# A change to a kernel

A Trainium2 kernel in raw Bass. Each change is traced through the code before it is run; then its result is given, and at the end why.

## The inputs

The reference program's inputs, by name, type and shape:

~~~text
x: float32 [16, 128, 128]
ctx_1024: float32 [16, 128, 128]
g_xattn: float32 [2]
g_ffn: float32 [2]
L0_xattn_w_q: float32 [128, 128]
L0_xattn_b_q: float32 [128]
L0_xattn_w_k: float32 [128, 128]
L0_xattn_b_k: float32 [128]
L0_xattn_w_v: float32 [128, 128]
L0_xattn_b_v: float32 [128]
L0_xattn_w_o: float32 [128, 128]
L0_xattn_b_o: float32 [128]
L0_ffn_gate_w: float32 [128, 64]
L0_ffn_shared_gate_w: float32 [128, 1]
L0_ffn_shared_gate_up_w: float32 [128, 512]
L0_ffn_shared_down_w: float32 [256, 128]
L0_ffn_expert_gate_up_w: float32 [64, 128, 128]
L0_ffn_expert_down_w: float32 [64, 64, 128]
L1_xattn_Wq: float32 [128, 128]
L1_xattn_bq: float32 [128]
L1_xattn_Wk: float32 [128, 128]
L1_xattn_bk: float32 [128]
L1_xattn_Wv: float32 [128, 128]
L1_xattn_bv: float32 [128]
L1_xattn_Wo: float32 [128, 128]
L1_xattn_bo: float32 [128]
L1_ffn_W: float32 [128, 128]
L1_ffn_b: float32 [128]
L1_ffn_V_r: float32 [128, 32]
L1_ffn_C: float32 [128, 32]
~~~

## The kernel

This version passes the check below. Parts that the changes do not touch are left out, as marked.

~~~python
from contextlib import ExitStack
import numpy as np
import concourse.bass as bass
from concourse import mybir
F32 = mybir.dt.float32
F16 = mybir.dt.float16
BF16 = mybir.dt.bfloat16
I32 = mybir.dt.int32
ALU = mybir.AluOpType
ACT = mybir.ActivationFunctionType
AXX = mybir.AxisListType.X
P = 128
NB = 16
D = 128
T = NB * P
HEADS, DH = 16, 8
G = 4
J = 4
SCALE = float(DH) ** -0.5
EXPERTS, TOPK, CAP = 64, 8, 64
# ... lines 21 to 23 left out
EG = 16
NG = EXPERTS // EG
DIG = 8
CH = NG * DIG
# ... lines 28 to 35 stand in the diff
    c[:, C_ID:C_ID + P] = np.eye(P)
# ... lines 37 to 50 stand in the diff
            return es.enter_context(nc.sbuf_tensor(name, shape, dt))
        def sem(name):
            return es.enter_context(nc.semaphore(name))
        bank = [es.enter_context(nc.psum_tensor(f"bank{i}", [P, 512], F32)) for i in range(8)]
        table = nc.dram_tensor("token_table", (T + 1, ROW), F32).ap()
# ... lines 56 to 75 stand in the diff
        negid_b = sb("negid_b", [P, P], BF16)
        tri_b = sb("tri_b", [P, P], BF16)
        ones_d = sb("ones_d", [P, G, 32])
        ident = CON[:, C_ID:C_ID + P]
# ... lines 80 to 87 stand in the diff
        KS = sb("KS", [P, 2, G, P], F16)
        VM = sb("VM", [P, 2, G, D])
        VM_p = VM[:, :, :, :].rearrange("p b g d -> p b (g d)")
        VM_blocks = [bass.AP(v.tensor, v.offset, [v.ap[0], [32, J], [D + DH, G], [1, DH]]) for v in (VM_p[:, 0, :], VM_p[:, 1, :])]
        NM = sb("NM", [P, G, J], BF16)
        E = STORE_B[:, :].rearrange("p (g n) -> p g n", g=G)
        RD = sb("RD", [P, D])
        CN = sb("CN", [P, 2, D])
        STATS = sb("STATS", [P, 2, 6])
        MV = sb("MV", [P, NB, 2])
        MV_now = sb("MV_now", [P, 2])
        RS3 = sb("RS3", [P, NB, 1])
        RS = RS3[:, :, 0]
        VE = sb("VE", [P, NB])
        NW = sb("NW", [P, 2, NB])
        TB = sb("TB", [P, NB, ROW])
        XNT = sb("XNT", [P, T])
        GW = sb("GW", [P, EXPERTS + 1])
        SGU = sb("SGU", [P, 2 * FS])
        SD = sb("SD", [P, 2, D])
        EGU = sb("EGU", [P, EXPERTS, 2 * FE])
        ED = sb("ED", [P, EXPERTS // 2, D])
        ROUTE = sb("ROUTE", [P, 4, NB, EXPERTS])
        LG = ROUTE[:, 0, :, :]
        LM = sb("LM", [P, NB, EXPERTS])
        MASK = sb("MASK", [P, NB, EXPERTS], BF16)
        POS = ROUTE[:, 1, :, :]
# ... lines 115 to 117 left out
        TOP = sb("TOP", [P, NB, 8])
        SUMS = sb("SUMS", [P, NB])
        SG = sb("SG", [P, NB])
        HOT = BIG[:, :].bitcast(F16).rearrange("p (w n e s) -> p w n e s", w=2, n=NB, s=DIG)
        GA = BIG[:, :].rearrange("p (c r) -> p c r", r=ROW)
# ... lines 123 to 135 left out
        HS = STORE_B[:, 1024:2048].rearrange("p (c n) -> p c n", c=2)
# ... lines 137 to 141 left out
        FWT = sb("FWT", [P, D])
        FVC = sb("FVC", [32, 2, D])
        zrow = sb("zrow", [1, ROW])
# ... lines 145 to 159 stand in the diff
        aggr_done, rs_step, rs_ready = sem("aggr_done"), sem("rs_step"), sem("rs_ready")
        zero_set, zero_st = sem("zero_set"), sem("zero_st")
        m_xn, m_tr, m_xt = sem("m_xn"), sem("m_tr"), sem("m_xt")
        m_lg, m_lgc, m_sub, m_exp, m_step, m_mask = (sem(n) for n in ("m_lg", "m_lgc", "m_sub", "m_exp", "m_step", "m_mask"))
        m_sg = sem("m_sg")
        m_pos, m_hot, m_ids, m_idx = sem("m_pos"), sem("m_hot"), sem("m_ids"), sem("m_idx")
        m_tab, m_tabw = sem("m_tab"), sem("m_tabw")
        g_in = [sem(f"g_in{g}") for g in range(NG)]
        g_tr, g_xt, g_up, g_tanh, g_h1, g_act, g_dn, g_yt, g_bk, g_ys, g_wd, g_own = (
            sem(n) for n in ("g_tr", "g_xt", "g_up", "g_tanh", "g_h1", "g_act", "g_dn", "g_yt", "g_bk", "g_ys", "g_wd", "g_own"))
        y_st = sem("y_st")
        h_mm, h_tanh, h_h1, h_act, h_dn, h_sh, h_x = (sem(n) for n in ("h_mm", "h_tanh", "h_h1", "h_act", "h_dn", "h_sh", "h_x"))
        p_in = [sem(f"p_in{i}") for i in range(4)]
        p_sum, p_x, p_st, p_mv = sem("p_sum"), sem("p_x"), sem("p_st"), sem("p_mv")
        f_w, f_wf, f_xn, f_tr, f_xt, f_mm, f_x = (sem(n) for n in ("f_w", "f_wf", "f_xn", "f_tr", "f_xt", "f_mm", "f_x"))
        f_st = [sem("f_st0"), sem("f_st1")]
        x_v = x.rearrange("(n p) d -> p n d", p=P)
        ctx_v = ctx.rearrange("(n p) d -> n p d", p=P)
# ... lines 178 to 180 left out
        def wait(eng, semaphore, value):
            if isinstance(value, int) and value <= 0:
                return
            eng.wait_ge(semaphore, value)
        def over_batches(eng, layer, step):
            def pair(i, last):
                for p in range(2):
                    step(i, p, NB * layer + 2 * i + p, last)
            pair(0, False)
            with eng.Fori(1, NB // 2 - 1) as i:
                pair(i, False)
            pair(NB // 2 - 1, True)
        block = es.enter_context(nc.Block())
# ... lines 194 to 200 stand in the diff
                b = i * 2 + p
                sp.dma_start(CXB[:, p, :], ctx_v[b, :, :]).then_inc(cx_in[p], 16)
            for p in range(2):
# ... lines 204 to 212 stand in the diff
            sp.dma_start(EGU[:, :, :], egu.rearrange("e h f -> h e f")).then_inc(ld_moe, 16)
            sp.dma_start(ED[:, :, :], edown.rearrange("(k u) i h -> (u i) k h", u=2)).then_inc(ld_moe, 16)
            sp.wait_ge(zero_set, 2)
            for n in range(4):
                sp.dma_start(parts_z[:, n * 4096:(n + 1) * 4096], ZERO).then_inc(zero_st, 16)
            sp.dma_start(table[0:1, :], zrow[:, :]).then_inc(zero_st, 16)
            with sp.Fori(1, NB // 2) as i:
                for p in range(2):
                    ctx_tile(i, p, i * 2 + p, False)
            sp.wait_ge(m_tab, 1)
            sp.dma_start(table[1:T + 1, :].rearrange("(n p) r -> p n r", p=P), TB[:, :, :]).then_inc(m_tabw, 16)
            for p in range(2):
                ctx_tile(0, p, NB + p, False)
            sp.wait_ge(y_st, 16 * CH)
            for n in range(NB):
                wait(sp, p_sum, n - 3)
                sp.dma_start(PART[:, n % 4, :], parts_v[n, :, :]).then_inc(p_in[n % 4], 16)
            with sp.Fori(1, NB // 2) as i:
                for p in range(2):
                    ctx_tile(i, p, i * 2 + (NB + p), False)
            for m in range(4):
                sp.wait_ge(f_x, m + 1)
                sp.dma_start(out_v[m], OT[:, m % 2, :, :]).then_inc(f_st[m % 2], 16)
            for s in f_st:
                sp.wait_ge(s, 32)
# ... lines 238 to 252 stand in the diff
            for g in range(NG):
                pool.wait_ge(m_idx, 1)
                for s in range(DIG):
# ... lines 256 to 264 left out
                                            YS[:, c, :], None, bounds_check=T * TOPK - 1,
                                            oob_is_err=False).then_inc(y_st, 16)
# ... lines 267 to 308 stand in the diff
                                   start=True, stop=True)
                mm.then_inc(max_mm, 1)
            def scores(p, g, B):
                wait(pe, exp_done, B * 4 + (g - 1))
                t = bank[2 + g % 2]
                pe.matmul(t[:, :], KS[:, p, g, :], QM[:, p, g, :, :], start=True, stop=False)
                wait(pe, max_got, B * 4 + (g + 1))
                for j in range(J):
                    mm = pe.matmul(t[:, j * P:(j + 1) * P], NM[:, g, j:j + 1].to_broadcast([P, P]), negid_b[:, :],
                                   start=False, stop=(j == J - 1))
                mm.then_inc(score_mm, 1)
            def weighted(p, g, B):
                if g == 0:
                    wait(pe, ctx_done, B - 1)
                    wait(pe, v_done, B + 1)
                wait(pe, exp_done, B * 4 + (g + 1))
                acc = bank[5 + p]
                for j in range(J):
                    pe.matmul(acc[32 * j:32 * j + 32, 0:P], VM[:, p, g, 32 * j:32 * j + 32],
                              E[:, g, j * P:(j + 1) * P], start=(g == 0), stop=(g == G - 1), skip_group_check=True)
                for j in range(J):
                    mm = pe.matmul(acc[32 * j:32 * j + 32, P:2 * P], ones_d[:, g, :], E[:, g, j * P:(j + 1) * P],
                                   start=False, stop=(g == G - 1), skip_group_check=True)
                mm.then_inc(pv_mm, 1)
# ... lines 333 to 358 stand in the diff
                def step(i, p, B, last):
                    q = 1 - p
                    end = last and p == 1
                    first = isinstance(i, int) and i == 0 and p == 0
                    for g in range(G):
                        if g < 2:
                            max_pass(p, g + 2, B)
                        elif not end:
# ... lines 367 to 369 left out
                        elif not end:
                            scores(q, 0, B + 1)
                        if g > 0:
# ... lines 373 to 388 stand in the diff
                                o_project(layer, q, B - 1, x_done, B - 1)
                        if layer == 0 and first and g == 0:
                            pe.wait_ge(bias_set, 3)
                over_batches(pe, layer, step)
                weighted(1, G - 1, B0 + NB - 1)
                o_project(layer, 1, B0 + NB - 1, x_done, B0 + NB - 1)
            attention(0)
            for m in range(4):
                pe.wait_ge(m_xn, m + 1)
                pe.wait_ge(x_done, NB)
                for n in range(4):
                    mm = pe.transpose(bank[m][:, n * P:(n + 1) * P], TB[:, 4 * m + n, 0:D], ident)
                mm.then_inc(m_tr, 1)
            pe.wait_ge(ld_moe, 80)
            for m in range(4):
                pe.wait_ge(m_xt, m + 1)
                for n in range(4):
                    t = 4 * m + n
                    mm = pe.matmul(bank[4 + m][:, n * 65:(n + 1) * 65], XNT[:, t * P:(t + 1) * P], GW[:, :],
                                   start=True, stop=True)
                mm.then_inc(m_lg, 1)
# ... lines 410 to 418 left out
            def shared_down(m):
# ... lines 420 to 422 left out
                for n in range(4):
                    for c in range(2):
                        mm = pe.matmul(bank[4][:, n * P:(n + 1) * P], HS[:, c, n * P:(n + 1) * P], SD[:, c, :],
# ... lines 426 to 429 left out
            for h in range(2):
                pe.matmul(bank[6 + h][:, :], tri_b[:, :], MASK[:, 8 * h:8 * h + 8, :], start=True, stop=False)
                for t in range(8 * h + 7):
                    lo = max(8 * h, t + 1)
                    n = 8 * h + 8 - lo
                    mm = pe.matmul(bank[6 + h][:, (lo - 8 * h) * 64:512], ones_b[:, :],
# ... lines 436 to 438 left out
            for t in range(NB):
                pe.wait_ge(m_hot, t + 1)
                for g in range(NG):
                    mm = pe.matmul(bank[5][:, g * P:(g + 1) * P], HOT[:, 0, t, EG * g:EG * g + EG, :],
# ... lines 443 to 448 left out
            def expert_in(g):
                pe.wait_ge(g_in[g], 16 * DIG)
                for h in range(2):
# ... lines 452 to 455 left out
                    for s in range(4):
                        mm = pe.transpose(bank[h][:, s * P:(s + 1) * P], GA[:, g * DIG + 4 * h + s, 0:D], ident)
                    mm.then_inc(g_tr, 1)
            def expert_up(g):
# ... lines 460 to 462 left out
                for k in range(EG // 2):
                    for w in range(2):
                        for u in range(2):
                            e = 2 * k + u
                            mm = pe.matmul(bank[2 + w][64 * u:64 * u + 64, k * CAP:(k + 1) * CAP],
# ... lines 468 to 470 left out
            def expert_down(g):
# ... lines 472 to 477 left out
                for u in range(2):
                    o = bank[4 + u][:, :].rearrange("p (s k a) -> p s k a", s=DIG, k=EG // 2)
                    for k in range(EG // 2):
                        mm = pe.matmul(o[:, :, k, :], ED[64 * u:64 * u + 64, g * (EG // 2) + k, :],
# ... lines 482 to 484 left out
            def expert_back(g):
                pe.wait_ge(g_yt, g + 1)
                for h in range(2):
# ... lines 488 to 491 left out
                    for s in range(4):
                        mm = pe.transpose(bank[6 + h][:, s * P:(s + 1) * P],
                                          YT[:, 4 * h + s, :, :, :].rearrange("p k u a -> p (k u a)"), ident)
                    mm.then_inc(g_bk, 1)
# ... lines 496 to 503 left out
            for m in range(4):
# ... lines 505 to 507 left out
                pe.wait_ge(x_done, 2 * NB)
                for n in range(4):
                    mm = pe.transpose(bank[m % 2][:, n * P:(n + 1) * P], TB[:, 4 * m + n, 0:D], ident)
                mm.then_inc(f_tr, 1)
                pe.wait_ge(f_xt, m + 1)
                if m >= 2:
                    pe.wait_ge(f_x, m - 1)
                for n in range(4):
# ... lines 516 to 560 stand in the diff
                act.activation(E[:, g, :], bank[2 + g % 2][:, :], ACT.Exp, scale=SCALE).then_inc(exp_done, 1)
# ... lines 562 to 590 stand in the diff
                act.wait_ge(m_tr, m + 1)
                act.activation(XNT[:, m * 512:(m + 1) * 512], bank[m][:, :], ACT.Copy).then_inc(m_xt, 1)
            act.wait_ge(m_sub, 1)
            act.activation(LM[:, :, :], LM[:, :, :], ACT.Exp).then_inc(m_exp, 1)
            act.activation(SG[:, :], SG[:, :], ACT.Tanh, scale=0.5).then_inc(m_exp, 1)
            for m in range(4):
                for c in range(2):
# ... lines 598 to 600 left out
                    act.activation(TS_[:, c, :], bank[c][:, :], ACT.Tanh, scale=0.5).then_inc(h_tanh, 1)
            for g in range(NG):
                for h in range(2):
# ... lines 604 to 606 left out
                    act.activation(XG[:, g % 2, 4 * h:4 * h + 4, :], bank[h][:, :].rearrange("p (s n) -> p s n", s=4),
                                   ACT.Copy).then_inc(g_xt, 1)
# ... lines 609 to 611 left out
                act.activation(TG[:, :], bank[2][:, :], ACT.Tanh, scale=0.5).then_inc(g_tanh, 1)
# ... lines 613 to 615 left out
                for u in range(2):
                    act.activation(YT[:, :, :, u, :], bank[4 + u][:, :].rearrange("p (s k a) -> p s k a", s=DIG, a=DIG),
                                   ACT.Copy).then_inc(g_own, 1)
# ... lines 619 to 621 left out
            for m in range(4):
                act.wait_ge(f_tr, m + 1)
                act.activation(XNT[:, m * 512:(m + 1) * 512], bank[m % 2][:, :], ACT.Copy).then_inc(f_xt, 1)
        @block.vector
        def _(dve):
            steps_taken = [0]
            def rsqrt_of_variances(lo, hi):
                def link(ins):
                    steps_taken[0] += 1
                    ins.then_inc(rs_step, 1)
                    dve.wait_ge(rs_step, steps_taken[0])
                c = slice(lo, hi)
                link(dve.tensor_scalar(VE[:, c], MV[:, c, 1], EPS, None, ALU.add))
                link(dve.tensor_scalar(RS[:, c].bitcast(I32), VE[:, c].bitcast(I32), -0.5, RSQRT_SEED, ALU.mult, ALU.add))
                for n in range(3):
# ... lines 637 to 639 left out
                    ins = dve.scalar_tensor_tensor(out=RS[:, c], in0=NW[:, 1, c], scalar=1.5, in1=RS[:, c],
                                                   op0=ALU.add, op1=ALU.mult)
                    if n < 2:
                        link(ins)
                ins.then_inc(rs_ready, 1)
            def normalised(i, p, B):
                wait(dve, tr_mm, B - 1)
# ... lines 647 to 660 stand in the diff
                if n >= 2:
                    dve.wait_ge(mv_done, n - 1)
# ... lines 663 to 665 left out
                if n == 3:
# ... lines 667 to 669 left out
                    for p in range(2):
                        normalised(0, p, p)
# ... lines 672 to 677 stand in the diff
            def output_biases():
                dve.wait_ge(bias_mm, 1)
                dve.wait_ge(ld_b, 32)
                dve.tensor_tensor(WF[:, :], bank[6][:, 2 * D:3 * D], FWT[:, :], ALU.add).then_inc(bias_set, 1)
# ... lines 682 to 719 stand in the diff
                dve.reciprocal(RD[:, :], bank[5 + p][:, D:2 * D]).then_inc(recip_done, 1)
            def normalise_context(p, B):
                wait(dve, recip_done, B + 1)
                wait(dve, o_mm, B - 1)
                dve.tensor_tensor(CN[:, p, :], bank[5 + p][:, 0:D], RD[:, :], ALU.mult).then_inc(ctx_done, 1)
            def residual(layer, i, p, B):
                wait(dve, o_mm, B + 1)
                b = i * 2 + p
                dve.scalar_tensor_tensor(out=X[:, b, :], in0=bank[7][:, 0:D], scalar=TH[:, layer:layer + 1],
                                         in1=X[:, b, :], op0=ALU.mult, op1=ALU.add).then_inc(x_done, 1)
            def before_statistics(layer, B):
                wait(dve, x_done, B + 1)
                wait(dve, mv_done, B + (NB + NB * layer - 1))
            def before_mean_variance(layer, B):
                wait(dve, stat_done, B + (NB + NB * layer + 1))
                wait(dve, mv_done, B + (NB + NB * layer))
            def statistics(layer, i, p, B):
                dve.bn_stats(STATS[:, p, :], X[:, i * 2 + p, :]).then_inc(stat_done, 1)
            def mean_variance(layer, i, p, B):
                dve.bn_aggr(MV_now[:, :], STATS[:, p, :]).then_inc(aggr_done, 1)
            def keep_mean_variance(layer, i, p, B):
                wait(dve, aggr_done, B + 1)
                dve.tensor_copy(MV[:, i * 2 + p, :], MV_now[:, :]).then_inc(mv_done, 1)
            def attention(layer):
                B0 = NB * layer
# ... lines 745 to 801 stand in the diff
                dve.wait_ge(mv_done, NB * (2 * layer + 2))
            attention(0)
            rsqrt_of_variances(0, NB)
            dve.wait_ge(rs_ready, 3)
            for t in range(NB):
                ins = dve.tensor_scalar(TB[:, t, 0:D], X[:, t, :], MV[:, t, 0:1], RS[:, t:t + 1], ALU.subtract, ALU.mult)
                if t % 4 == 3:
                    ins.then_inc(m_xn, 1)
            step_n = [0]
            def link(ins):
                step_n[0] += 1
                ins.then_inc(m_step, 1)
# ... lines 814 to 820 left out
            for t in range(NB):
                ins = dve.max(TOP[:, t, :], LG[:, t, :])
            link(ins)
            for t in range(NB):
                ins = dve.match_replace(POS[:, t, :], TOP[:, t, :], LG[:, t, :], -3.0e38)
            dve.tensor_tensor(LM[:, :, :], LG[:, :, :], TOP[:, :, 0:1].to_broadcast([P, NB, EXPERTS]),
                              ALU.subtract).then_inc(m_sub, 1)
# ... lines 828 to 838 left out
            for h in range(2):
                ins = dve.tensor_copy(POS[:, 8 * h:8 * h + 8, :].rearrange("p n e -> p (n e)"), bank[6 + h][:, :])
# ... lines 841 to 918 left out
            for n in range(NB):
# ... lines 920 to 923 left out
                dve.scalar_tensor_tensor(out=X[:, n, :], in0=ysum[:, n % 2, :], scalar=TH[:, 2:3], in1=X[:, n, :],
                                         op0=ALU.mult, op1=ALU.add).then_inc(p_x, 1)
# ... lines 926 to 935 left out
            for t in range(NB):
                ins = dve.tensor_scalar(TB[:, t, 0:D], X[:, t, :], MV[:, t, 0:1], RS[:, t:t + 1], ALU.subtract, ALU.mult)
                if t % 4 == 3:
                    ins.then_inc(f_xn, 1)
            for m in range(4):
# ... lines 941 to 943 left out
                dve.scalar_tensor_tensor(out=OT[:, m % 2, :, :].rearrange("p n d -> p (n d)"), in0=bank[2 + m % 2][:, :],
                                         scalar=TH[:, 3:4], in1=X[:, 4 * m:4 * m + 4, :].rearrange("p n d -> p (n d)"),
                                         op0=ALU.mult, op1=ALU.add).then_inc(f_x, 1)
def kernel(x, ctx_1024, g_xattn, g_ffn, L0_xattn_w_q, L0_xattn_b_q, L0_xattn_w_k, L0_xattn_b_k, L0_xattn_w_v,
           L0_xattn_b_v, L0_xattn_w_o, L0_xattn_b_o, L0_ffn_gate_w, L0_ffn_shared_gate_w, L0_ffn_shared_gate_up_w,
           L0_ffn_shared_down_w, L0_ffn_expert_gate_up_w, L0_ffn_expert_down_w, L1_xattn_Wq, L1_xattn_bq,
           L1_xattn_Wk, L1_xattn_bk, L1_xattn_Wv, L1_xattn_bv, L1_xattn_Wo, L1_xattn_bo, L1_ffn_W, L1_ffn_b,
# ... lines 951 to 958 stand in the diff
              (a(L1_xattn_Wq).T, a(L1_xattn_Wk).T, a(L1_xattn_Wv).T, a(L1_xattn_Wo).T, a(L1_xattn_bq), a(L1_xattn_bk),
               a(L1_xattn_bv), a(L1_xattn_bo))]
    data = {
# ... lines 962 to 973 stand in the diff
        "sdown": a(L0_ffn_shared_down_w),
        "egu": a(L0_ffn_expert_gate_up_w),
        "edown": a(L0_ffn_expert_down_w),
# ... lines 977 to 982 left out
    for name, v in data.items():
        v = np.ascontiguousarray(v)
# ... lines 985 to 987 left out
    program(nc, out=out, **aps)
    r = run_bass_kernel_spmd(nc, [arrays], core_ids=[0])
    return r.results[0]["out_0"].reshape(NB, P, D)
~~~

## The check

Each version is built for the chip and then run in the instruction-level simulator with its race detector on. The run must end, and the outputs must be finite and agree with the reference within bounds. A version can fail by a data race, a semaphore race, a deadlock, NaN or inf, wrong values, a read of memory that it has not written, or a refusal by the build. The simulator fills memory that was never written with NaN and refuses most reads of bytes that still belong to an earlier tile.

## Change 1, to the kernel above

~~~diff
--- before.py
+++ after.py
@@ -28,8 +28,8 @@
 ROW = 256
 EPS = 1e-5
 RSQRT_SEED = float(0x5F3759DF)
-C_ID, C_TRI, C_QUAD, C_KLO, C_QLO, C_SPLIT, C_OWN, C_DIG, C_TOK, C_TOK8 = 0, 128, 256, 260, 261, 262, 265, 281, 289, 305
-NCONST = 321
+C_ID, C_TRI, C_QUAD, C_OWN, C_DIG, C_TOK, C_TOK8 = 0, 128, 256, 260, 276, 284, 300
+NCONST = 316
 def shape_constants():
     c = np.zeros((P, NCONST), np.float32)
     p = np.arange(P)
@@ -37,14 +37,12 @@
     c[:, C_TRI:C_TRI + P] = p[:, None] < p[None, :]
     for j in range(J):
         c[:, C_QUAD + j] = p // 32 == j
-    c[:, C_KLO] = (p % 32) // 8 >= 2
-    c[:, C_QLO] = (p // 8) % 2 == 1
     c[:, C_OWN:C_OWN + EG] = p[:, None] // DIG == np.arange(EG)[None, :]
     c[:, C_DIG:C_DIG + DIG] = np.arange(DIG)
     c[:, C_TOK:C_TOK + NB] = p[:, None] + P * np.arange(NB)[None, :] + 1
     c[:, C_TOK8:C_TOK8 + NB] = TOPK * (p[:, None] + P * np.arange(NB)[None, :])
     return c
-def program(nc, x, ctx, consts, wrep, wv, wo, brep, brow, bvcol, gates, gate_w, sgu, sdown, egu, edown,
+def program(nc, x, ctx, consts, wqkvo, bcol, brow, gates, gate_w, sgu, sdown, egu, edown,
             ffn_wt, ffn_vt, ffn_ct, out):
     with ExitStack() as es:
         def sb(name, shape, dt=F32):
@@ -56,20 +54,14 @@
         parts = nc.dram_tensor("expert_parts", (T * TOPK, D), F32).ap()
         X = sb("X", [P, NB, D])
         CON = sb("CON", [P, NCONST])
-        WREP = sb("WREP", [P, 2, 2, 512])
-        WV = sb("WV", [P, 2, D])
-        WO = sb("WO", [P, 2, D])
+        W = sb("W", [P, 2, 4, D])
+        BC = sb("BC", [P, 2, 3])
         NBO = 3 * D
-        NBR = 2 * 2 * 512 + NBO
         BIG = sb("BIG", [P, 8192])
         BR = BIG[:, 0:NBO]
         BR_rest = BIG[:, NBO:2 * NBO]
         BR_part = BIG[:, 2 * NBO:3 * NBO].bitcast(BF16).rearrange("p (k n) -> p k n", k=2)
-        BQK = sb("BQK", [P, 16])
-        BQ_rest = sb("BQ_rest", [P, 16])
-        BQ3 = sb("BQ3", [P, 3, 16], BF16)
-        B3 = sb("B3", [P, NBR], BF16)
-        BVC = sb("BVC", [P, 2])
+        B3 = sb("B3", [P, NBO], BF16)
         GT = sb("GT", [P, 4])
         TH = sb("TH", [P, 4])
         ones_b = sb("ones_b", [P, P], BF16)
@@ -80,8 +72,9 @@
         CXB = sb("CXB", [P, 2, D])
         XN = sb("XN", [P, 2, D])
         XC = sb("XC", [P, 2, 2 * D])
-        LO = sb("LO", [P, 2, 512], F16)
-        QS = sb("QS", [P, 1, 512], F16)
+        HL = sb("HL", [P, 2, 2, P], F16)
+        SEL = sb("SEL", [P, 2, 2, G, P], F16)
+        QS = sb("QS", [P, 512], F16)
         STORE_A = sb("STORE_A", [P, 2048])
         STORE_B = sb("STORE_B", [P, 2048])
         QM = STORE_A[:, :].bitcast(F16).rearrange("p (b g j q) -> p b g j q", b=2, g=G, j=J)
@@ -145,15 +138,15 @@
         OT = EGU[:, 0:8, :].rearrange("p (b n) d -> p b n d", b=2)
         ld_con, ld_w, ld_b, ld_moe, ld_ffn = (sem(n) for n in ("ld_con", "ld_w", "ld_b", "ld_moe", "ld_ffn"))
         ld_x = [sem(f"ld_x{m}") for m in range(4)]
-        ld_w0, ld_w1, ld_bqk, bqk_set, bqk_in = (sem(n) for n in ("ld_w0", "ld_w1", "ld_bqk", "bqk_set", "bqk_in"))
+        ld_w0, sel_zero, sel_set = sem("ld_w0"), sem("sel_zero"), sem("sel_set")
         cx_in = [sem("cx_in0"), sem("cx_in1")]
         const_set, dve_set, bias_mm, bias_set = sem("const_set"), sem("dve_set"), sem("bias_mm"), sem("bias_set")
         gates_done = sem("gates_done")
         max_mm, max_got, score_mm, exp_done, pv_mm = (sem(n) for n in ("max_mm", "max_got", "score_mm", "exp_done", "pv_mm"))
         xn_done, tr_mm, xc_done = sem("xn_done"), sem("tr_mm"), sem("xc_done")
-        q_mm, q_low, q_split = sem("q_mm"), sem("q_low"), sem("q_split")
-        q_masked, q_masked3 = sem("q_masked"), sem("q_masked3")
-        k_mm, k_low, k_split = sem("k_mm"), sem("k_low"), sem("k_split")
+        qk_mm, hi_done, split_done = sem("qk_mm"), sem("hi_done"), sem("split_done")
+        qs_mm, q_stacked, q_masked = sem("qs_mm"), sem("q_stacked"), sem("q_masked")
+        ks_mm, k_stacked = sem("ks_mm"), sem("k_stacked")
         v_mm, v_done = sem("v_mm"), sem("v_done")
         recip_done, ctx_done, o_mm, x_done, stat_done, mv_done = (
             sem(n) for n in ("recip_done", "ctx_done", "o_mm", "x_done", "stat_done", "mv_done"))
@@ -194,7 +187,6 @@
         @block.sync
         def _(sp):
             sp.dma_start(X[:, 0:4, :], x_v[:, 0:4, :]).then_inc(ld_x[0], 16)
-            sp.dma_start(BQK[:, :], brep.rearrange("(p c) -> p c", p=P)).then_inc(ld_bqk, 16)
             sp.dma_start(CON[:, :], consts).then_inc(ld_con, 16)
             def ctx_tile(i, p, B, last):
                 wait(sp, tr_mm, B - 1)
@@ -204,9 +196,9 @@
                 ctx_tile(0, p, p, False)
             for m in range(1, 4):
                 sp.dma_start(X[:, 4 * m:4 * m + 4, :], x_v[:, 4 * m:4 * m + 4, :]).then_inc(ld_x[m], 16)
-            sp.wait_ge(bqk_set, 2)
-            for k in range(3):
-                sp.dma_start(B3[32 * k:32 * k + 1, 0:2048], BQ3[:, k, :]).then_inc(bqk_in, 16)
+            sp.wait_ge(ld_w, 16)
+            sp.wait_ge(ld_ffn, 48)
+            sp.wait_ge(ld_b, 32)
             sp.dma_start(GW[:, :], gate_w).then_inc(ld_moe, 16)
             sp.dma_start(SGU[:, :], sgu).then_inc(ld_moe, 16)
             sp.dma_start(SD[:, :, :], sdown.rearrange("(c p) d -> p c d", p=P)).then_inc(ld_moe, 16)
@@ -238,15 +230,16 @@
         @block.gpsimd
         def _(pool):
             pool.memset(ones_b[:, :], 1.0).then_inc(const_set, 1)
-            pool.memset(B3[:, :], 0.0).then_inc(bqk_set, 1)
+            pool.memset(SEL[:, :, :, :, :], 0.0).then_inc(sel_zero, 1)
             pool.memset(ones_d[:, :, :], 0.0).then_inc(const_set, 1)
             pool.wait_ge(const_set, 2)
             for g in range(G):
                 pool.memset(ones_d[:, g, g * DH:(g + 1) * DH], 1.0).then_inc(const_set, 1)
             pool.memset(VM[:, :, :, :], 0.0).then_inc(const_set, 1)
+            pool.memset(B3[:, :], 0.0).then_inc(const_set, 1)
             pool.memset(zrow[:, :], float(T * TOPK)).then_inc(const_set, 1)
             pool.memset(ZERO, 0.0).then_inc(zero_set, 1)
-            pool.wait_ge(const_set, 8)
+            pool.wait_ge(const_set, 9)
             pool.memset(zrow[:, 0:D + EXPERTS], 0.0).then_inc(zero_set, 1)
             pool.wait_ge(zero_st, 80)
             pool.wait_ge(m_tabw, 16)
@@ -267,42 +260,48 @@
         @block.tensor
         def _(pe):
             def output_biases():
-                pe.wait_ge(ld_w, 48)
+                pe.wait_ge(ld_w, 16)
                 pe.wait_ge(ld_ffn, 48)
                 for layer in range(2):
-                    pe.matmul(bank[6][:, layer * D:(layer + 1) * D], BVC[:, layer:layer + 1].to_broadcast([P, P]),
-                              WO[:, layer, :], start=True, stop=True)
+                    pe.matmul(bank[6][:, layer * D:(layer + 1) * D], BC[:, layer, 2:3].to_broadcast([P, P]),
+                              W[:, layer, 3, :], start=True, stop=True)
                 pe.matmul(bank[6][:, 2 * D:3 * D], FVC[:, 0, :], FVC[:, 1, :], start=True, stop=True).then_inc(bias_mm, 1)
             def transposes(layer, i, p, B):
                 wait(pe, xn_done, B + 1)
                 pe.wait_ge(cx_in[p], i * 16 + (NB // 2 * layer + 1) * 16)
-                wait(pe, v_done, B)
+                wait(pe, split_done, B)
+                wait(pe, x_done, B - 3)
                 pe.transpose(bank[7][:, 0:D], XN[:, p, :], ident)
                 pe.transpose(bank[7][:, D:2 * D], CXB[:, p, :], ident).then_inc(tr_mm, 1)
-            def project(layer, which, moving, last_out):
+            def v_project(layer, p, B, last):
+                if last:
+                    wait(pe, x_done, B - 2)
+                else:
+                    wait(pe, xc_done, B + 2)
+                pe.matmul(bank[7][:, 0:D], XC[:, p, D:2 * D], W[:, layer, 2, :], start=True, stop=True).then_inc(v_mm, 1)
+            def qk_project(layer, p, B):
+                wait(pe, xc_done, B + 1)
+                for which in range(2):
+                    mm = pe.matmul(bank[7][:, (1 + which) * D:(2 + which) * D], W[:, layer, which, :],
+                                   XC[:, p, which * D:(which + 1) * D], start=True, stop=True)
+                mm.then_inc(qk_mm, 1)
+            def stack(which, done):
                 for g in range(G):
-                    pe.matmul(bank[4][:, g * P:(g + 1) * P], WREP[:, layer, which, g * P:(g + 1) * P], moving,
-                              start=True, stop=False)
-                    off = (layer * 2 + which) * 512 + g * P
-                    mm = pe.matmul(bank[4][:, g * P:(g + 1) * P], B3[:, off:off + P], ones_b[:, :],
-                                   start=False, stop=True)
-                mm.then_inc(last_out, 1)
-            def q_project(layer, p, B):
-                wait(pe, xc_done, B + 1)
-                wait(pe, k_split, B)
-                project(layer, 0, XC[:, p, 0:D], q_mm)
-            def k_project(layer, p, B):
-                wait(pe, q_split, B + 1)
-                project(layer, 1, XC[:, p, D:2 * D], k_mm)
-            def v_project(layer, p, B):
-                wait(pe, xc_done, B + 1)
-                wait(pe, x_done, B - 2)
-                pe.matmul(bank[7][:, 0:D], XC[:, p, D:2 * D], WV[:, layer, :], start=True, stop=True).then_inc(v_mm, 1)
+                    for part in range(2):
+                        mm = pe.matmul(bank[4][:, g * P:(g + 1) * P], SEL[:, which, part, g, :], HL[:, which, part, :],
+                                       start=(part == 0), stop=(part == 1))
+                mm.then_inc(done, 1)
+            def q_stack(B):
+                wait(pe, split_done, B + 1)
+                wait(pe, k_stacked, B)
+                stack(0, qs_mm)
+            def k_stack(B):
+                wait(pe, q_stacked, B + 1)
+                stack(1, ks_mm)
             def max_pass(p, g, B):
                 if g == 0:
                     wait(pe, q_masked, B + 1)
-                    wait(pe, q_masked3, B + 1)
-                    wait(pe, k_split, B + 1)
+                    wait(pe, k_stacked, B + 1)
                 wait(pe, max_got, B * 4 + (g - 1))
                 for j in range(J):
                     mm = pe.matmul(bank[g % 2][:, j * P:(j + 1) * P], QM[:, p, g, j, :], KS[:, p, g, :],
@@ -333,26 +332,29 @@
             def o_project(layer, p, B, read, value):
                 wait(pe, ctx_done, B + 1)
                 wait(pe, read, value)
-                off = 2048 + layer * D
-                pe.matmul(bank[7][:, 0:D], CN[:, p, :], WO[:, layer, :], start=True, stop=False)
+                off = layer * D
+                pe.matmul(bank[7][:, 0:D], CN[:, p, :], W[:, layer, 3, :], start=True, stop=False)
                 pe.matmul(bank[7][:, 0:D], ones_b[:, :], B3[:, off:off + D], start=False, stop=True).then_inc(o_mm, 1)
             def attention(layer):
                 B0 = NB * layer
                 pe.wait_ge(ld_con, 16)
                 transposes(layer, 0, 0, B0)
                 if layer == 0:
-                    pe.wait_ge(ld_w0, 16)
-                    pe.wait_ge(bqk_in, 48)
-                    pe.wait_ge(const_set, 8)
+                    pe.wait_ge(ld_w0, 32)
                 else:
-                    pe.wait_ge(ld_w1, 16)
-                q_project(layer, 0, B0)
-                k_project(layer, 0, B0)
+                    pe.wait_ge(ld_w, 16)
+                v_project(layer, 0, B0, True)
+                qk_project(layer, 0, B0)
+                transposes(layer, 0, 1, B0 + 1)
                 if layer == 0:
+                    pe.wait_ge(sel_set, 1)
+                q_stack(B0)
+                k_stack(B0)
+                qk_project(layer, 1, B0 + 1)
+                if layer == 0:
+                    pe.wait_ge(const_set, 9)
                     output_biases()
-                v_project(layer, 0, B0)
-                transposes(layer, 0, 1, B0 + 1)
-                q_project(layer, 1, B0 + 1)
+                q_stack(B0 + 1)
                 max_pass(0, 0, B0)
                 max_pass(0, 1, B0)
                 scores(0, 0, B0)
@@ -373,16 +375,19 @@
                             weighted(p, g - 1, B)
                         elif not first:
                             weighted(q, G - 1, B - 1)
+                        if g == 0 and not last:
+                            transposes(layer, i + 1, p, B + 2)
                         if g == 0 and not end:
-                            k_project(layer, q, B + 1)
-                            v_project(layer, q, B + 1)
+                            k_stack(B + 1)
+                        if g == 1 and not end:
+                            v_project(layer, q, B + 1, last)
                         if g == 1 and not last:
-                            transposes(layer, i + 1, p, B + 2)
-                        if g == 2 and not last:
-                            q_project(layer, p, B + 2)
+                            qk_project(layer, p, B + 2)
+                        if g == 3 and not last:
+                            q_stack(B + 2)
                         if g == 3 and not first:
                             if not last:
-                                o_project(layer, q, B - 1, xc_done, B + 3)
+                                o_project(layer, q, B - 1, split_done, B + 3)
                             elif p == 0:
                                 o_project(layer, q, B - 1, v_done, B + 2)
                             else:
@@ -516,45 +521,45 @@
                     t = 4 * m + n
                     pe.matmul(bank[2 + m % 2][:, n * P:(n + 1) * P], XNT[:, t * P:(t + 1) * P], WF[:, :],
                               start=True, stop=False)
-                    mm = pe.matmul(bank[2 + m % 2][:, n * P:(n + 1) * P], ones_b[:, :], B3[:, 2048 + 2 * D:NBR],
+                    mm = pe.matmul(bank[2 + m % 2][:, n * P:(n + 1) * P], ones_b[:, :], B3[:, 2 * D:NBO],
                                    start=False, stop=True)
                 mm.then_inc(f_mm, 1)
         @block.scalar
         def _(act):
-            act.dma_start(WREP[:, 0, :, :], wrep[:, 0, :, :]).then_inc(ld_w0, 16)
-            act.dma_start(WV[:, :, :], wv).then_inc(ld_w, 16)
-            act.dma_start(WO[:, :, :], wo).then_inc(ld_w, 16)
-            act.dma_start(BVC[:, :], bvcol).then_inc(ld_w, 16)
+            act.dma_start(W[:, 0, :, :], wqkvo[:, 0, :, :]).then_inc(ld_w0, 16)
+            act.dma_start(BC[:, :, :], bcol).then_inc(ld_w0, 16)
+            act.dma_start(W[:, 1, :, :], wqkvo[:, 1, :, :]).then_inc(ld_w, 16)
             act.dma_start(GT[:, :], gates.rearrange("(a n) -> a n", a=1).to_broadcast([P, 4])).then_inc(ld_b, 16)
             act.dma_start(BR[:, :], brow.rearrange("(a n) -> a n", a=1).to_broadcast([P, NBO])).then_inc(ld_b, 16)
             act.dma_start(FWT[:, :], ffn_wt).then_inc(ld_ffn, 16)
             act.dma_start(FVC[:, 0, :], ffn_vt).then_inc(ld_ffn, 16)
             act.dma_start(FVC[:, 1, :], ffn_ct).then_inc(ld_ffn, 16)
-            act.dma_start(WREP[:, 1, :, :], wrep[:, 1, :, :]).then_inc(ld_w1, 16)
             act.wait_ge(ld_b, 32)
             act.activation(TH[:, :], GT[:, :], ACT.Tanh).then_inc(gates_done, 1)
             def transposed(p, B):
                 wait(act, tr_mm, B + 1)
                 wait(act, v_mm, B - 1)
                 act.activation(XC[:, p, :], bank[7][:, 0:2 * D], ACT.Copy).then_inc(xc_done, 1)
-            def q_low_part(B):
-                wait(act, q_mm, B + 1)
-                wait(act, q_split, B)
-                act.activation(LO[:, 0, :], bank[4][:, :], ACT.Copy, scale=CON[:, C_QLO:C_QLO + 1]).then_inc(q_low, 1)
-            def k_low_part(B):
-                wait(act, k_mm, B + 1)
-                wait(act, k_split, B)
-                act.activation(LO[:, 1, :], bank[4][:, :], ACT.Copy, scale=CON[:, C_KLO:C_KLO + 1]).then_inc(k_low, 1)
-            def q_mask3(p, B):
-                wait(act, q_split, B + 1)
-                wait(act, score_mm, B * 4 - 4)
-                act.activation(QM[:, p, :, J - 1, :], QS[:, 0, :].rearrange("p (g q) -> p g q", g=G), ACT.Copy,
-                               scale=CON[:, C_QUAD + J - 1:C_QUAD + J]).then_inc(q_masked3, 1)
             def values(p, B):
                 wait(act, v_mm, B + 1)
                 wait(act, pv_mm, B * 4 - 4)
                 act.activation(VM_blocks[p], bank[7][:, 0:D].rearrange("p (j g d) -> p j g d", j=J, g=G),
                                ACT.Copy).then_inc(v_done, 1)
+            def high_parts(layer, B):
+                wait(act, qk_mm, B + 1)
+                wait(act, ks_mm, B)
+                act.activation(HL[:, 0, 0, :], bank[7][:, D:2 * D], ACT.Identity, bias=BC[:, layer, 0:1])
+                act.activation(HL[:, 1, 0, :], bank[7][:, 2 * D:3 * D], ACT.Identity,
+                               bias=BC[:, layer, 1:2]).then_inc(hi_done, 1)
+            def q_stack_out(B):
+                wait(act, qs_mm, B + 1)
+                wait(act, q_masked, B)
+                act.activation(QS[:, :], bank[4][:, :], ACT.Copy).then_inc(q_stacked, 1)
+            def k_stack_out(p, B):
+                wait(act, ks_mm, B + 1)
+                wait(act, score_mm, B * 4 - 4)
+                act.activation(KS[:, p, :, :].rearrange("p g k -> p (g k)"), bank[4][:, :],
+                               ACT.Copy).then_inc(k_stacked, 1)
             def exponentials(g, B):
                 wait(act, score_mm, B * 4 + (g + 1))
                 wait(act, pv_mm, B * 4 + (g - 3))
@@ -562,29 +567,31 @@
             def attention(layer):
                 B0 = NB * layer
                 transposed(0, B0)
-                q_low_part(B0)
-                k_low_part(B0)
-                q_mask3(0, B0)
                 values(0, B0)
+                high_parts(layer, B0)
                 transposed(1, B0 + 1)
-                q_low_part(B0 + 1)
+                q_stack_out(B0)
+                k_stack_out(0, B0)
+                high_parts(layer, B0 + 1)
                 exponentials(0, B0)
                 def step(i, p, B, last):
                     end = last and p == 1
                     q = 1 - p
                     for g in range(G):
+                        if g == 0 and not end:
+                            q_stack_out(B + 1)
                         if g < 3:
                             exponentials(g + 1, B)
                         elif not end:
                             exponentials(0, B + 1)
+                        if g == 0 and not last:
+                            transposed(p, B + 2)
                         if g == 0 and not end:
-                            q_mask3(q, B + 1)
-                            k_low_part(B + 1)
+                            k_stack_out(q, B + 1)
+                        if g == 1 and not end:
                             values(q, B + 1)
                         if g == 1 and not last:
-                            transposed(p, B + 2)
-                        if g == 2 and not last:
-                            q_low_part(B + 2)
+                            high_parts(layer, B + 2)
                 over_batches(act, layer, step)
             attention(0)
             for m in range(4):
@@ -647,14 +654,6 @@
                 b = i * 2 + p
                 dve.tensor_scalar(XN[:, p, :], X[:, b, :], MV[:, b, 0:1], RS3[:, b, :],
                                   ALU.subtract, ALU.mult).then_inc(xn_done, 1)
-            dve.wait_ge(ld_bqk, 16)
-            dve.tensor_copy(BQ3[:, 0, :], BQK[:, :]).then_inc(dve_set, 1)
-            dve.wait_ge(dve_set, 1)
-            dve.tensor_tensor(BQ_rest[:, :], BQK[:, :], BQ3[:, 0, :], ALU.subtract).then_inc(dve_set, 1)
-            dve.wait_ge(dve_set, 2)
-            dve.tensor_copy(BQ3[:, 1, :], BQ_rest[:, :]).then_inc(dve_set, 1)
-            dve.wait_ge(dve_set, 3)
-            dve.tensor_tensor(BQ3[:, 2, :], BQ_rest[:, :], BQ3[:, 1, :], ALU.subtract).then_inc(bqk_set, 1)
             for n in range(NB):
                 if n % 4 == 0:
                     dve.wait_ge(ld_x[n // 4], 16)
@@ -672,6 +671,15 @@
                     dve.wait_ge(ld_con, 16)
                     dve.tensor_scalar(negid_b[:, :], ident, -1.0, None, ALU.mult).then_inc(dve_set, 1)
                     dve.tensor_copy(tri_b[:, :], CON[:, C_TRI:C_TRI + P]).then_inc(dve_set, 1)
+                    dve.wait_ge(sel_zero, 1)
+                    rows = ident.rearrange("p (j g d) -> p j g d", j=J, g=G)
+                    for g in range(G):
+                        for part in range(2):
+                            for t in range(2):
+                                for which, term in ((0, 2 * t + part), (1, 2 * part + t)):
+                                    out_rows = SEL[:, which, part, g, :].rearrange("p (j t d) -> p j t d", j=J, t=4)
+                                    ins = dve.tensor_copy(out_rows[:, :, term, :], rows[:, :, g, :])
+                    ins.then_inc(sel_set, 1)
             dve.wait_ge(mv_done, NB)
             rsqrt_of_variances(4, NB)
             dve.wait_ge(rs_ready, 2)
@@ -682,38 +690,36 @@
                 dve.tensor_tensor(BR[:, 0:2 * D], bank[6][:, 0:2 * D], BR[:, 0:2 * D], ALU.add).then_inc(bias_set, 1)
                 dve.wait_ge(bias_set, 2)
                 dve.tensor_copy(BR_part[:, 0, :], BR[:, :]).then_inc(dve_set, 1)
+                dve.wait_ge(dve_set, 3)
+                dve.tensor_tensor(BR_rest[:, :], BR[:, :], BR_part[:, 0, :], ALU.subtract).then_inc(dve_set, 1)
+                dve.wait_ge(dve_set, 4)
+                dve.tensor_copy(BR_part[:, 1, :], BR_rest[:, :]).then_inc(dve_set, 1)
+                dve.wait_ge(dve_set, 5)
+                dve.tensor_tensor(BR[:, :], BR_rest[:, :], BR_part[:, 1, :], ALU.subtract).then_inc(dve_set, 1)
                 dve.wait_ge(dve_set, 6)
-                dve.tensor_tensor(BR_rest[:, :], BR[:, :], BR_part[:, 0, :], ALU.subtract).then_inc(dve_set, 1)
-                dve.wait_ge(dve_set, 7)
-                dve.tensor_copy(BR_part[:, 1, :], BR_rest[:, :]).then_inc(dve_set, 1)
-                dve.wait_ge(dve_set, 8)
-                dve.tensor_tensor(BR[:, :], BR_rest[:, :], BR_part[:, 1, :], ALU.subtract).then_inc(dve_set, 1)
-                dve.wait_ge(dve_set, 9)
-                dve.tensor_copy(B3[0:1, 2048:NBR], BR_part[0:1, 0, :])
-                dve.tensor_copy(B3[32:33, 2048:NBR], BR_part[32:33, 1, :])
-                dve.tensor_copy(B3[64:65, 2048:NBR], BR[64:65, :]).then_inc(bias_set, 1)
+                dve.wait_ge(const_set, 9)
+                dve.tensor_copy(B3[0:1, 0:NBO], BR_part[0:1, 0, :])
+                dve.tensor_copy(B3[32:33, 0:NBO], BR_part[32:33, 1, :])
+                dve.tensor_copy(B3[64:65, 0:NBO], BR[64:65, :]).then_inc(bias_set, 1)
             def maxima(g, B):
                 wait(dve, max_mm, B * 4 + (g + 1))
                 wait(dve, score_mm, B * 4 + (g - 3))
                 dve.tensor_reduce(NM[:, g, :], bank[g % 2][:, :].rearrange("p (j k) -> p j k", j=J), AXX,
                                   ALU.max).then_inc(max_got, 1)
-            def q_parts(B):
-                wait(dve, q_low, B + 1)
-                wait(dve, q_masked, B)
-                wait(dve, q_masked3, B)
-                dve.tensor_tensor(QS[:, 0, :], bank[4][:, :], LO[:, 0, :], ALU.subtract).then_inc(q_split, 1)
+            def low_parts(layer, B):
+                wait(dve, hi_done, B + 1)
+                for which in range(2):
+                    ins = dve.scalar_tensor_tensor(out=HL[:, which, 1, :], in0=bank[7][:, (1 + which) * D:(2 + which) * D],
+                                                   scalar=BC[:, layer, which:which + 1], in1=HL[:, which, 0, :],
+                                                   op0=ALU.add, op1=ALU.subtract)
+                ins.then_inc(split_done, 1)
             def q_mask(p, B):
-                wait(dve, q_split, B + 1)
+                wait(dve, q_stacked, B + 1)
                 wait(dve, score_mm, B * 4 - 4)
-                for j in range(J - 1):
-                    ins = dve.tensor_scalar(QM[:, p, :, j, :], QS[:, 0, :].rearrange("p (g q) -> p g q", g=G),
+                for j in range(J):
+                    ins = dve.tensor_scalar(QM[:, p, :, j, :], QS[:, :].rearrange("p (g q) -> p g q", g=G),
                                             CON[:, C_QUAD + j:C_QUAD + j + 1], None, ALU.mult)
                 ins.then_inc(q_masked, 1)
-            def k_parts(p, B):
-                wait(dve, k_low, B + 1)
-                wait(dve, score_mm, B * 4 - 4)
-                dve.tensor_tensor(KS[:, p, :, :].rearrange("p g k -> p (g k)"), bank[4][:, :], LO[:, 1, :],
-                                  ALU.subtract).then_inc(k_split, 1)
             def reciprocals(p, B):
                 wait(dve, pv_mm, B * 4 + 4)
                 wait(dve, ctx_done, B)
@@ -745,57 +751,55 @@
                 if layer > 0:
                     for p in range(2):
                         normalised(0, p, B0 + p)
-                q_parts(B0)
+                low_parts(layer, B0)
                 q_mask(0, B0)
-                k_parts(0, B0)
+                low_parts(layer, B0 + 1)
                 if layer == 0:
                     output_biases()
                 maxima(0, B0)
                 maxima(1, B0)
-                q_parts(B0 + 1)
                 def step(i, p, B, last):
                     q = 1 - p
                     end = last and p == 1
                     first = isinstance(i, int) and i == 0
                     one_back = i - 1 if p == 0 else i
+                    alone = first and p == 0
                     for g in range(G):
-                        if g == 0 and not first:
-                            residual(layer, i - 1, p, B - 2)
+                        if g == 0 and not last:
+                            normalised(i + 1, p, B + 2)
+                        if g == 3 and not alone:
+                            residual(layer, one_back, q, B - 1)
+                            before_statistics(layer, B - 1)
                         if g == 1 and not first:
-                            before_statistics(layer, B - 2)
+                            before_mean_variance(layer, B - 2)
                         if g < 2:
                             maxima(g + 2, B)
                         elif not end:
                             maxima(g - 2, B + 1)
                         if g == 0 and not end:
                             q_mask(q, B + 1)
-                        if g == 1:
-                            if not first:
-                                statistics(layer, i - 1, p, B - 2)
-                            if not end:
-                                k_parts(q, B + 1)
-                        if g == 2 and not (first and p == 0):
-                            if not first:
-                                before_mean_variance(layer, B - 2)
+                        if g == 1 and not first:
+                            mean_variance(layer, i - 1, p, B - 2)
+                        if g == 1 and not alone:
                             reciprocals(q, B - 1)
-                            if not first:
-                                mean_variance(layer, i - 1, p, B - 2)
+                        if g == 1 and not first:
+                            keep_mean_variance(layer, i - 1, p, B - 2)
+                        if g == 1 and not alone:
                             normalise_context(q, B - 1)
-                            if not first:
-                                keep_mean_variance(layer, i - 1, p, B - 2)
-                        if g == 0 and not last:
-                            normalised(i + 1, p, B + 2)
-                        if g == 3 and not last:
-                            q_parts(B + 2)
+                        if g == 2 and not last:
+                            low_parts(layer, B + 2)
+                        if g == 3 and not alone:
+                            statistics(layer, one_back, q, B - 1)
                 over_batches(dve, layer, step)
                 n = NB // 2 - 1
                 B1 = B0 + NB - 1
                 reciprocals(1, B1)
                 normalise_context(1, B1)
                 for p in range(2):
-                    residual(layer, n, p, B1 - 1 + p)
-                    before_statistics(layer, B1 - 1 + p)
-                    statistics(layer, n, p, B1 - 1 + p)
+                    if p == 1:
+                        residual(layer, n, p, B1 - 1 + p)
+                        before_statistics(layer, B1 - 1 + p)
+                        statistics(layer, n, p, B1 - 1 + p)
                     before_mean_variance(layer, B1 - 1 + p)
                     mean_variance(layer, n, p, B1 - 1 + p)
                     keep_mean_variance(layer, n, p, B1 - 1 + p)
@@ -951,8 +955,6 @@
            L1_ffn_V_r, L1_ffn_C):
     import concourse.bacc as bacc
     from concourse.bass_utils import run_bass_kernel_spmd
-    g, j, t, d = np.meshgrid(np.arange(G), np.arange(J), np.arange(4), np.arange(DH), indexing="ij")
-    cols = ((J * j + g) * DH + d + 0 * t).reshape(-1)
     a = np.asarray
     layers = [(a(L0_xattn_w_q), a(L0_xattn_w_k), a(L0_xattn_w_v), a(L0_xattn_w_o), a(L0_xattn_b_q), a(L0_xattn_b_k),
                a(L0_xattn_b_v), a(L0_xattn_b_o)),
@@ -962,12 +964,9 @@
         "x": a(x).reshape(T, D),
         "ctx": a(ctx_1024).reshape(T, D),
         "consts": shape_constants(),
-        "wrep": np.stack([np.stack([w[0][:, cols], w[1][:, cols]], 1) for w in layers], 1),
-        "wv": np.stack([w[2] for w in layers], 1),
-        "wo": np.stack([w[3] for w in layers], 1),
-        "brep": np.concatenate([w[k][cols] for w in layers for k in (4, 5)]),
+        "wqkvo": np.stack([np.stack(w[0:4], 1) for w in layers], 1),
+        "bcol": np.stack([np.stack(w[4:7], 1) for w in layers], 1),
         "brow": np.concatenate([layers[0][7], layers[1][7], a(L1_ffn_b)]),
-        "bvcol": np.stack([w[6] for w in layers], 1),
         "gates": np.concatenate([a(g_xattn), a(g_ffn)]),
         "gate_w": np.concatenate([a(L0_ffn_gate_w), a(L0_ffn_shared_gate_w)], 1),
         "sgu": a(L0_ffn_shared_gate_up_w),
~~~

### Trace

1. The hunks, in order.
 - Constants: C_KLO, C_QLO, C_SPLIT are dropped and NCONST becomes 316.
 - Buffers: WREP, WV, WO become W [P,2,4,D]. BQK, BQ3, BVC become BC [P,2,3]. B3 shrinks to NBO = 384 columns. LO becomes HL and SEL, and QS becomes [P,512].
 - Semaphores: sel_zero, sel_set, qk_mm, hi_done, split_done, qs_mm, q_stacked, ks_mm, k_stacked replace the q_/k_ low and split set.
 - Sync: the BQ3 copies go; waits on ld_w 16, ld_ffn 48 and ld_b 32 come in.
 - Gpsimd: SEL is zeroed first; const_set rises to 9.
 - Tensor: q and k are projected into bank 7 columns D:3D, then stacked through SEL into bank 4. v_project has a new wait, and the step order changes.
 - Scalar: W and BC loads, high_parts, q_stack_out, k_stack_out.
 - Vector: SEL is filled, low_parts and q_mask change, and the residual and statistics order changes.
 - Host: wqkvo and bcol arrays.

2. Constants. C_QUAD 256 + 4 = 260, C_OWN 260 + 16 = 276, C_DIG 276 + 8 = 284, C_TOK 284 + 16 = 300, C_TOK8 300 + 16 = 316 = NCONST. The table closes. wqkvo stacks four [D,D] matrices on axis 1, then layers on axis 1, giving [128,2,4,128], which is W's shape. bcol is [128,2,3], which is BC's.

3. const_set: ones_b 1, ones_d 1, four ones_d blocks, VM, B3, zrow make 9. The waits for 9 agree. dve_set: negid_b and tri_b make 2, then BR_part 0 makes 3, BR_rest 4, BR_part 1 5, BR 6. The waits 3, 4, 5, 6 agree. The DVE waits const_set 9 before writing B3, so the B3 memset is ordered.

4. SEL: the DVE waits `sel_zero` 1 before the copies. The last copy increments sel_set, and VectorE's queue is strict FIFO. PE waits `pe.wait_ge(sel_set, 1)` before the first q_stack. For each g, part and t the terms are 2t+part (q) and 2·part+t (k); both cover 0..3. So q rows carry parts 0,1,0,1 and k rows 0,0,1,1, all four hi/lo products. This closes.

5. The start of attention on PE, layer 0, B0 = 0. The order is:
 `transposes(layer, 0, 0, B0)`, `pe.wait_ge(ld_w0, 32)`, `v_project(layer, 0, B0, True)`, `qk_project(layer, 0, B0)`.
 transposes(0) writes bank 7 columns 0:256 and raises tr_mm to 1. ACT's transposed(0) waits tr_mm 1 and then runs `act.activation(XC[:, p, :], bank[7][:, 0:2 * D], ACT.Copy).then_inc(xc_done, 1)`. The question is whether v_project(0) waits for that copy.

6. v_project with last = True takes the branch `wait(pe, x_done, B - 2)`. With B = 0 the value is -2, and the helper has `if isinstance(value, int) and value <= 0: return`. No wait is emitted. The other branch, `wait(pe, xc_done, B + 2)`, is not taken. The removed code had `wait(pe, xc_done, B + 1)` on every call.

7. Could another wait cover it? `ld_w0` reaches 32 from two DMAs that ACT issues at the head of its stream (W layer 0 and BC). Their completion says nothing about the later activation. The ld_con wait stands before transposes. The waits within transposes (xn_done, cx_in, split_done, x_done) precede tr_mm, which itself gates the ACT copy. The first PE wait on xc_done is inside qk_project, after v_project. So nothing orders the copy before v_project.

8. Consequence: `pe.matmul(bank[7][:, 0:D], XC[:, p, D:2 * D], ...)` reads XC[:,0,128:256] while ACT writes it, or before. It also writes bank 7 columns 0:128, which the same ACT copy is reading. By the Trainium skill's PSUM page, a TensorE write and a ScalarE read of one bank and quadrant at once raise a collision, so a semaphore must guard the bank. Both pairs are unordered on every schedule. Since PE goes straight on, XC is probably still unwritten.

9. Layer 1, B0 = 16: the wait is x_done 14, already met by layer 0's sixteen residuals. The same two pairs are unordered again.

10. The other v_project calls. Middle, B = 6: v_project(q, 7, False) waits xc_done 9, so transposed(8) has left bank 7; XC[:,1] still holds batch 7. Last pair, B = 14: v_project(1, 15, True) waits x_done 13, so residual 12 has read bank 7. xc_done 16 was waited by qk_project(15) in step 13. These are sound for XC.

11. Next question: does qk_project follow v_project safely? In step 6, g == 1, v_project(7) is followed at once by qk_project(8), whose xc_done 9 is already met. ACT's values(7) reads bank 7 columns 0:128 once v_mm is 8, while qk_project writes columns 128:384. The bytes differ but bank and quadrants agree, and no v_done wait stands between. That is a possible bank conflict by the same page; whether the check treats disjoint columns so is not shown. It recurs in every step but the last pair.

12. transposes(B+2) in step 6 waits split_done 8 (low_parts(7)) and x_done 5 (residual 4). values(6) precedes high_parts(7) on ACT, a strict FIFO, so split_done covers it. o_project(5) waits split_done 9, which covers values(7) and high_parts(8) likewise. In the last pair v_done covers it.

13. Stacks: q_stack(B+2) waits k_stacked B+2, so bank 4 has been read by k_stack_out(B+1). k_stack(B+1) waits q_stacked B+2. HL is rewritten by high_parts(B+2) after ks_mm B+2, that is after k_stack(B+1); the low halves follow through hi_done. QS rewriting waits q_masked. These close. No cycle shows: DVE low_parts(1) at the start needs hi_done 2, which needs ks_mm 1, which needs q_stacked and then k_stack(0), none of which needs a later DVE step.

14. Weighing. Step 8 is certain: the opening v_project has lost its order after the XC copy, for both XC and bank 7, at the first batch. It comes ahead of the merely possible conflict of step 11. A read of unwritten XC is the same fault seen otherwise. The forecast is that the race detector reports an unordered access.

Verdict before the run: it fails with a data race (chance of passing: 4 in 100).

### Result

The version failed with a data race.

~~~text
PsumBankConflict: PSUM bank conflict (core 0): Activation READ(bank7) and the earlier PE WRITE(bank7) both use PSUM bank 7, partitions 0-31, and nothing orders them: the earlier instruction is PE instruction #3 and engine Activation is only synchronized with PE instructions through #2.
Prior Instruction I-428 :  PE Matmult wait:S[ld_w0]>=32 out=[dt.float32@bank7_set:[[512, 128], [1, 128]]] in=[dt.float32@W_set+256:[[1024, 128], [1, 128]], dt.float32@XC_set+128:[[512, 128], [1, 128]]] start_tensor_calc=True stop_tensor_calc=True tile_size=(128, 128) tile_position=(0, 0)  update:S[v_mm]++1
Current Instruction I-2595 : ACT Activation wait:S[tr_mm]>=1 out=[dt.float32@XC_set:[[512, 128], [1, 256]]] in=[dt.float32@bank7_set:[[512, 128], [1, 256]], 0, 1, 0] func=ActivationFunctionType.Copy  update:S[xc_done]++1
~~~

## Trying a fix

Steps 5 to 8: I-428 is v_project(0) and I-2595 transposed(0); PE instruction #2 is the transpose before it. The patch adds the lost `xc_done` wait, `v_done` waits for step 11's pair, and an earlier `const_set` wait, since `values` otherwise races the `VM` memset.

~~~diff
--- before.py
+++ after.py
@@ -277,8 +277,10 @@
                 if last:
                     wait(pe, x_done, B - 2)
+                    wait(pe, xc_done, B + 1)
                 else:
                     wait(pe, xc_done, B + 2)
                 pe.matmul(bank[7][:, 0:D], XC[:, p, D:2 * D], W[:, layer, 2, :], start=True, stop=True).then_inc(v_mm, 1)
             def qk_project(layer, p, B):
+                wait(pe, v_done, B)
                 wait(pe, xc_done, B + 1)
                 for which in range(2):
@@ -342,7 +344,9 @@
                 if layer == 0:
                     pe.wait_ge(ld_w0, 32)
+                    pe.wait_ge(const_set, 9)
                 else:
                     pe.wait_ge(ld_w, 16)
                 v_project(layer, 0, B0, True)
+                wait(pe, v_done, B0 + 1)
                 qk_project(layer, 0, B0)
                 transposes(layer, 0, 1, B0 + 1)
@@ -353,5 +357,4 @@
                 qk_project(layer, 1, B0 + 1)
                 if layer == 0:
-                    pe.wait_ge(const_set, 9)
                     output_biases()
                 q_stack(B0 + 1)
~~~

transposed(0) now precedes v_project(0), and each `values` read of bank 7 precedes the next qk_project. The risk is a cycle: in step B, values(B+1) needs v_mm B+2 and pv_mm 4B, both raised by PE work ahead of qk_project(B+2), so none appears. The Pool reaches const_set 9 without waiting on PE. Left-out lines and the reordered residuals remain the chief doubt. Chance of passing: 84 in 100.

The patched version passed the check.

The run confirms the patch as a whole; no hunk was tested alone, and it was not run on a chip. It cures the reported fault. The `v_done` and earlier `const_set` waits rest on the code and give up two overlaps: `qk_project` beside `values`, and the opening projections beside the Pool's memsets. In the last pair the new `xc_done` wait adds nothing, as the trace's step 10 shows. No other place to mend is evident.

## Why change 1 failed

The deciding rule is printed in the message and stated by the Trainium skill's PSUM page: two engines on one bank and quadrant must be ordered. Before the change, `v_project` waited `xc_done` B + 1 on every call. PE also waited `const_set` 8 ahead of the first projection, which put the `VM` memset before `values`. A chip could be harmed, by a collision and by projecting an XC not yet written (not run).

The trace in hindsight. Steps 6 and 7 decided it: the wait of -2 vanishes and no other wait covers the copy. Step 1 is loose in one point that changes nothing: the memset of `ones_b` comes before that of SEL.

Step 3 counted `const_set` to 9 but passed over who writes VM after its memset. In the failing version `values(0)` does so after `v_mm`, while PE waits `const_set` only later. The code leaves that pair unordered; no run reported it.

Step 11 missed that the opening of each layer has the same pair: `qk_project(layer, 0, B0)` follows `v_project` beside `values(0, B0)`. The patched version orders it in both places. The reported pair overlaps in columns, so whether the check also refuses disjoint columns of a bank stays open; the skill's rule goes by bank and quadrant.

To carry over. When a change makes a wait depend on a flag or replaces one semaphore by another, evaluate its value at the first batch of each layer: a wait that falls to zero or below is not emitted, and one that earlier work has already met (step 9) orders nothing new. A reader of the same PSUM bank, or the writer of an operand, may then lose its only order. When a wait moves later, check what it also ordered on other engines.
